# A change to a kernel

A Trainium2 kernel in raw Bass. Each change is traced through the code before it is run; then its result is given, and at the end why.

## The inputs

From the reference program:

~~~python
kernel_name = 'mk_gnn_preln_d2_gnn_r8_b230d1'
~~~

The reference program's inputs, by name, type and shape:

~~~text
x: float32 [6250, 256]
src: int32 [100000]
dst: int32 [100000]
edge_type_64: int32 [100000]
L0_gnn_w_in: float32 [256, 256]
L0_gnn_b_in: float32 [256]
L0_gnn_ln1_g: float32 [2, 256]
L0_gnn_ln1_b: float32 [2, 256]
L0_gnn_ln2_g: float32 [2, 256]
L0_gnn_ln2_b: float32 [2, 256]
L0_gnn_wq: float32 [2, 256, 256]
L0_gnn_bq: float32 [2, 256]
L0_gnn_wk: float32 [2, 256, 256]
L0_gnn_bk: float32 [2, 256]
L0_gnn_wv: float32 [2, 256, 256]
L0_gnn_bv: float32 [2, 256]
L0_gnn_wo: float32 [2, 256, 256]
L0_gnn_bo: float32 [2, 256]
L0_gnn_w1: float32 [2, 256, 1024]
L0_gnn_b1: float32 [2, 1024]
L0_gnn_w2: float32 [2, 1024, 256]
L0_gnn_b2: float32 [2, 256]
L1_gnn_query_emb: float32 [256]
L1_gnn_Wq: float32 [256, 256]
L1_gnn_bq: float32 [256]
L1_gnn_Wk: float32 [256, 256]
L1_gnn_bk: float32 [256]
L1_gnn_Wv: float32 [256, 256]
L1_gnn_bv: float32 [256]
L1_gnn_rel_w: float32 [64, 64]
L1_gnn_Wo: float32 [256, 256]
L1_gnn_bo: float32 [256]
L1_gnn_gamma: float32 [256]
L1_gnn_beta: float32 [256]
~~~

## The kernel

This version passes the check below. Parts that the changes do not touch are left out, as marked.

~~~python
from contextlib import ExitStack, nullcontext
import numpy as np
import concourse.bass as bass
from concourse import mybir
F32 = mybir.dt.float32
I32 = mybir.dt.int32
BF16 = mybir.dt.bfloat16
ALU = mybir.AluOpType
ACT = mybir.ActivationFunctionType
AX_X = mybir.AxisListType.X
P = 128
N = 6250
E = 100000
D = 256
F = 1024
NB = -(-N // P)
NPAD = NB * P
KD = D // P
KF = F // P
EP = -(-E // P)
EPAD = EP * P
CH = 4
CPS = 6
W = CH * CPS
KMAX = NB + E // W
# ... lines 26 to 31 stand in the diff
EPS = 1e-5
REC = 5 * D
assert EP == HB * NHB * 2 and NB == 49
HEADS = [8, 8, 4]
RING = 4
SETTLED = []
DEPTH = 3
SCATTER_LAG = 4
def settle(eng):
    eng.sem_inc(SETTLED[0], 1)
class Steps:
    def __init__(self, eng, sem, base=0):
        self.eng, self.sem, self.base, self.n = eng, sem, base, 0
    def __call__(self, ins):
        self.n += 1
        ins.then_inc(self.sem, 1)
        self.eng.wait_ge(self.sem, self.base + self.n)
class Passed:
    def __init__(self, eng, semaphore, by=1):
        self.eng, self.semaphore, self.by = eng, semaphore, by
        self.count = eng.alloc_register()
        eng.reg_mov(self.count, 0)
    def wait(self):
        self.eng.reg_add(self.count, self.count, self.by)
        self.eng.wait_ge(self.semaphore, self.eng.snap(self.count, min_val=1))
def pick(eng, which, do, choices=(0, 1)):
# ... lines 58 to 70 left out
def build(nc, x, src, dst, edge_type_64, w, out):
    with ExitStack() as ctx:
        def sb(name, shape, dt=F32):
            return ctx.enter_context(nc.sbuf_tensor(name, shape, dt))
# ... lines 75 to 87 left out
        rec_dram = [dram(f"rec_dram{l}", [NB, P, REC]) for l in range(3)]
# ... lines 89 to 98 left out
        ident_b = sb("ident_b", [P, P], BF16)
        iota_f = sb("iota_f", [P, P])
        part_f = sb("part_f", [P, 1])
        ones_rows = sb("ones_rows", [3, P], BF16)
        zeros_b = sb("zeros_b", [P, D], BF16)
        node_rank = sb("node_rank", [P, NB + 1, 4], I32)
        has_edge = sb("has_edge", [P, NB])
        no_edge = sb("no_edge", [P, NB])
        block_row = sb("block_row", [1, NB * 2], I32)
# ... lines 108 to 120 stand in the diff
        ln1 = sb("ln1", [P, 2, 2, KD])
        ln2 = sb("ln2", [P, 2, 2, KD])
        query = sb("query", [P, KD])
        gamma = sb("gamma", [P, D])
        beta = sb("beta", [P, D])
        rel = sb("rel", [P, 2 * TYPES])
        rel_rest = sb("rel_rest", [P, 2 * TYPES])
        rel_part = sb("rel_part", [P, 3, 2 * TYPES], BF16)
        rec_in = sb("rec_in", [P, RING, REC])
# ... lines 130 to 132 left out
        meta = sb("meta", [P, 2, 2 * W])
# ... lines 134 to 148 left out
        aggT = sb("aggT", [P, KD, P])
# ... lines 150 to 157 left out
        rs = sb("rs", [P, 2, 2])
        eps_col = sb("eps_col", [P, 1])
        ps_t = pb("ps_t", [P, 512])[:, 0:D].rearrange("p (c n) -> p c n", c=KD)
        ps_t2_w = pb("ps_t2_w", [P, 512])
        ps_t2 = ps_t2_w[:, 0:D].rearrange("p (c n) -> p c n", c=KD)
# ... lines 163 to 172 stand in the diff
        lo_b = carve(EP, BF16)
        hi_b = carve(EP, BF16)
        iota_b = carve(P, BF16)
        oh_lo = [carve(HB * P, BF16).rearrange("p (t n) -> p t n", n=P) for _ in range(2)]
        oh_hi = [carve(HB * NB, BF16).rearrange("p (t n) -> p t n", n=NB) for _ in range(2)]
        EW = EP + W
# ... lines 179 to 192 left out
        before = carve(CLASSES * NB)
# ... lines 194 to 227 left out
        t_winst = [sem(f"t_winst{u}") for u in range(2)]
        t_row = sem("t_row")
        t_w = sem("t_w")
        windows_v = windows.rearrange("(p c t) w -> p c (t w)", p=P, t=HB)
        def bias_load(at, row):
# ... lines 233 to 240 stand in the diff
            (beta[:], w["L1_gnn_beta"].rearrange("(a n) -> a n", a=1).broadcast_to([P, D])),
            (rel[0:TYPES, 0:TYPES], w["L1_gnn_rel_w"]),
            (rel[TYPES:2 * TYPES, TYPES:2 * TYPES], w["L1_gnn_rel_w"]),
        ]
        for l in range(2):
            for c, k in enumerate("qkv"):
# ... lines 247 to 262 left out
        with nc.Block() as block:
            @block.sync
            def _(sp):
                sp.dma_start(dst_i, dst.rearrange("(p t) -> p t", p=P)).then_inc(t_ld, 16)
                for n, a in enumerate((src, edge_type_64)):
                    sp.dma_start(edge_i[:, n * EW:(n + 1) * EW],
                                 bass.AP(tensor=a.tensor, offset=0, ap=[[EP, P], [1, EW]])).then_inc(t_ld_edges, 16)
# ... lines 270 to 299 left out
            def _(act):
                act.wait_ge(t_ld_edges, 32)
                settle(act)
                with act.Fori(0, NHB) as i:
                    for u in range(2):
# ... lines 305 to 307 left out
                        for n in range(2):
                            at = edge_i[:, bass.ds(n * EW + (i * 2 + u) * HB, 1)]
                            at = bass.AP(tensor=at.tensor, offset=at.offset, ap=[at.ap[0], [1, HB], [1, W]])
# ... lines 311 to 313 left out
            def _(pe):
# ... lines 315 to 317 left out
                with pe.Fori(0, NHB) as i:
                    for u in range(2):
                        pe.wait_ge(t_oh, i * 2 + u + 2)
                        for t in range(HB):
                            mm = nc.tensor.matmul(ps_w[:, 0:NB], oh_lo[u][:, t, :], oh_hi[u][:, t, :], start=False,
# ... lines 323 to 338 left out
            def _(dve):
# ... lines 340 to 365 left out
                with dve.Fori(0, NHB) as i:
                    for u in range(2):
                        with dve.If(i >= 1):
                            counted.wait()
                            settle(dve)
                        at = bass.ds((i * 2 + u) * HB, HB)
# ... lines 372 to 374 left out
                        nc.vector.tensor_tensor(
                            oh_hi[u], iota_b[:, 0:NB].unsqueeze(1).broadcast_to([P, HB, NB]),
                            hi_b[:, at].unsqueeze(2).broadcast_to([P, HB, NB]), ALU.is_equal).then_inc(t_oh, 1)
                dve.wait_ge(t_hist, NHB * 2)
                nc.vector.tensor_copy(deg, ps_w[:, 0:NB]).then_inc(t_deg, 1)
# ... lines 380 to 387 left out
                nc.vector.tensor_tensor(member_v, cls.unsqueeze(1).broadcast_to([P, CLASSES, NB]),
                                        cls_iota.unsqueeze(2).broadcast_to([P, CLASSES, NB]),
                                        ALU.is_equal).then_inc(t_member, 1)
                dve.wait_ge(t_member, 1)
                for g in range(GR):
                    dve.wait_ge(t_grp, g + 1)
                    nc.vector.tensor_copy(before[:, g * GC:(g + 1) * GC], ps_big[:, 0, 0:GC])
                    nc.vector.tensor_copy(count[:, g * GC:(g + 1) * GC], ps_big[:, 1, 0:GC]).then_inc(t_grpcopied, 1)
# ... lines 396 to 421 left out
                nc.vector.tensor_scalar(no_edge[:], deg_rank, 0.0, None, ALU.is_equal).then_inc(t_degr, 1)
# ... lines 423 to 431 left out
                ceil_div(b0[:, 3:4], b0[:, 2:3], CPS)
                step(nc.vector.tensor_scalar(b0[:, 4:5], b0[:, 3:4], -1.0, -float(CPS), ALU.add, ALU.mult))
                step(nc.vector.tensor_tensor(b0[:, 4:5], b0[:, 4:5], b0[:, 2:3], ALU.add))
                nc.vector.tensor_copy(bt_out[0:NB, 0:1], b0[:, 4:5])
                nc.vector.tensor_scalar(bt_out[0:NB, 1:2], b0[:, 3:4], 1.0, None, ALU.subtract).then_inc(t_bt, 1)
                step(nc.vector.tensor_scalar(rel_rest[:], rel[:], 0.2, None, ALU.mult))
                for n in range(3):
# ... lines 439 to 444 stand in the diff
                self.eng = eng
                self.chunks = eng.alloc_register()
                self.rounds = eng.alloc_register()
                eng.reg_mov(self.chunks, 0)
                eng.reg_mov(self.rounds, 0)
            def next(self, b):
                def word(c, lo, hi):
                    sl = slice(2 * b + c, 2 * b + c + 1) if isinstance(b, int) else bass.ds(2 * b + c, 1)
                    return self.eng.value_load(block_row[0:1, sl], min_val=lo, max_val=hi)
                last, earlier = word(0, 1, CPS), word(1, 0, KMAX)
                before = [self.eng.snap(reg, min_val=0, max_val=most)
                          for reg, most in ((self.chunks, KMAX * CPS), (self.rounds, KMAX))]
                self.eng.reg_add(self.chunks, self.chunks, earlier * CPS + last)
                self.eng.reg_add(self.rounds, self.rounds, earlier + 1)
                return last, before[0], earlier, before[1]
        def round_number(k):
            return nc.s_assert_within(k, 0, KMAX - 1, skip_runtime_bounds_check_because="a block has a round per W edges of its fullest node at most")
        def one(parity):
            return slice(parity, parity + 1) if isinstance(parity, int) else bass.ds(parity, 1)
        def flat(ap):
            return ap.rearrange("p a n -> p (a n)")
        def stats(step, n, of, done):
# ... lines 467 to 469 left out
            nc.vector.bn_aggr(mv[:, n, :], bns[:, n, :]).then_inc(done, 1)
        def deviation(n, done):
            nc.scalar.activation(sd[:, n:n + 1], mv[:, n, 1:2], ACT.Sqrt, bias=eps_col[:]).then_inc(done, 1)
        def scales(step, n, done):
            step(nc.vector.reciprocal(rs[:, n, 0:1], sd[:, n:n + 1]))
            nc.vector.tensor_scalar(rs[:, n, 1:2], mv[:, n, 0:1], rs[:, n, 0:1], -1.0, ALU.mult,
                                    ALU.mult).then_inc(done, 1)
        def transposes(to, of, done):
            for c in range(KD):
                mm = nc.tensor.transpose(to[:, c, :], of[:, c * P:(c + 1) * P], ident[:])
            mm.then_inc(done, 1)
        def bias(to, at):
            nc.tensor.matmul(to, ones_rows[:], bias_parts[:, at:at + to.shape[-1]], start=True, stop=False)
        def project(to, ofT, wt, at, cols=(0, D)):
            a, z = cols
            bias(to, at + a)
            for c in range(KD):
                mm = nc.tensor.matmul(to, ofT[:, c, :], wt[:, c, a:z], start=False, stop=(c == KD - 1))
            return mm
        def project_qkv(l, ofT, done):
            project(ps_qk, ofT, w_qkv[l], B_QKV + 3 * l * D, (0, 2 * D))
            project(ps_v[:, 0:D], ofT, w_qkv[l], B_QKV + 3 * l * D, (2 * D, 3 * D)).then_inc(done, 1)
# ... lines 492 to 508 left out
        def part(b, a, z):
            return flat(rec_in[:, one(b % RING), a * D:z * D])
        def exists(b):
            return not isinstance(b, int) or 0 <= b < NB
        with nc.Block() as block:
            @block.sync
            def _(sp):
                blocks = Blocks(sp)
                with sp.Fori(0, NB) as b:
                    _, _, earlier, before_b = blocks.next(b)
                    with sp.Fori(0, earlier + 1) as j:
                        k = round_number(before_b + j)
                        sp.wait_ge(p_slot, k + 1)
                        sp.dma_start(slot_index[bass.ds(k, 1)].rearrange("a p w -> p (a w)"),
                                     flat(idx[:, one(k % 2), :])).then_inc(p_slotst, 16)
                        sp.dma_start(slot_meta[bass.ds(k, 1)].rearrange("a p w -> p (a w)"),
                                     flat(meta[:, one(k % 2), :])).then_inc(p_slotst, 16)
# ... lines 526 to 528 left out
            def _(pool):
# ... lines 530 to 564 left out
                blocks = Blocks(pool)
# ... lines 566 to 580 left out
            def _(dve):
# ... lines 582 to 659 left out
                blocks = Blocks(dve)
# ... lines 661 to 670 left out
            def _(act):
                def record(b):
                    act.wait_ge(p_qkv, b + 1)
                    nc.scalar.copy(part(b, 0, 2), ps_qk)
                    nc.scalar.copy(part(b, 2, 3), ps_v[:, 0:D]).then_inc(p_rec, 1)
# ... lines 676 to 679 left out
                    act.dma_start(rec_dram[0][one(b)].rearrange("a p n -> p (a n)"), part(b, 0, 5)).then_inc(p_recst, 16)
                def iteration(b):
# ... lines 682 to 687 left out
                    if exists(b):
                        act.wait_ge(p_rsa, b + 1)
                        nc.scalar.activation(xna[:], part(b, 4, 5), ACT.Relu, scale=rs[:, 0, 0:1],
                                             bias=rs[:, 0, 1:2]).then_inc(p_xna, 1)
                    if exists(b - 1):
                        act.wait_ge(p_rsb, b)
                        nc.scalar.activation(xnb[:], part(b - 1, 3, 4), ACT.Identity, scale=rs[:, 1, 0:1],
                                             bias=rs[:, 1, 1:2]).then_inc(p_xnb, 1)
                    if exists(b):
                        act.wait_ge(p_ta, b + 1)
                        nc.scalar.copy(xnaT[:], ps_t).then_inc(p_taT, 1)
                    if exists(b - 1):
                        act.wait_ge(p_tb, b)
                        for c in range(KD):
                            ins = nc.scalar.activation(xnbT[:, c, :], ps_t2[:, c, :], ACT.Identity,
                                                       scale=ln1[:, 0, 0, c:c + 1], bias=ln1[:, 0, 1, c:c + 1])
# ... lines 704 to 713 left out
            def _(pe):
                def iteration(b):
# ... lines 716 to 721 left out
                    if exists(b):
                        pe.wait_ge(p_taT, b + 1)
                        project(ps_w[:, 0:D], xnaT, w_in, B_IN).then_inc(p_h, 1)
# ... lines 725 to 730 left out
                iteration(0)
                iteration(1)
                with pe.Fori(2, NB) as b:
                    iteration(b)
                iteration(NB)
# ... lines 736 to 742 stand in the diff
        for l in range(3):
            H = HEADS[l]
            DH = D // H
            scale = 1.0 / float(np.sqrt(DH))
            typed = l == 2
# ... lines 748 to 754 left out
            scw = sc[:, 0:W * H]
            smw = sm[:, 0:(W + 1) * H]
            exw = ex[:, 0:(W + 1) * H]
            chunks = kv[:].rearrange("p (r s) d -> p r s d", s=CH)
            def last_round(counts):
# ... lines 760 to 771 stand in the diff
                    with eng.Fori(0, earlier) as j:
                        do(round_number(rounds_before + j), chunks_before + j * CPS, CPS)
                    eng.nop()
            with nc.Block() as block:
# ... lines 776 to 786 stand in the diff
                            with sp.If(k >= 2):
                                arrived.wait()
                                settle(sp)
                            with sp.If(k >= 1):
                                sp.wait_ge(s["idx"], 16 * k)
                                settle(sp)
                            sp.dma_start(flat(idx[:, one(k % 2), :]),
                                         slot_index[bass.ds(k, 1)].rearrange("a p w -> p (a w)")).then_inc(s["idx"], 16)
                            with sp.If(k >= 2):
                                scored.wait()
                                settle(sp)
                            with sp.If(k >= 1):
                                sp.wait_ge(s["meta"], 16 * k)
# ... lines 800 to 813 stand in the diff
                    scattered = Passed(pool, s["scat"], 16)
                    def scatter(par):
                        def do(u):
                            if typed:
                                to, of = out, rec_out[:, u, 0:D]
# ... lines 819 to 823 left out
                        recorded.wait()
                        settle(pool)
                        pick(pool, par, do)
                        scattered.wait()
# ... lines 828 to 843 left out
                    blocks = Blocks(pool)
                    with pool.Fori(0, NB) as b:
                        counts = blocks.next(b)
                        def gathers(k, _, filled):
                            pool.wait_ge(s["idx"], 16 * (k + 1))
                            settle(pool)
                            with pool.If(k >= 2):
                                summed.wait()
                                settle(pool)
                            pick(pool, k % 2, lambda u: gather_round(u, k, filled))
                        earlier_rounds(pool, counts, gathers)
                        gathers(*last_round(counts))
                        with pool.If(b >= SCATTER_LAG):
                            scatter(b % 2)
                    for b in range(NB - SCATTER_LAG, NB):
# ... lines 859 to 877 stand in the diff
                        q = flat(rec_in[:, one(b % RING), 0:D]).unsqueeze(1).broadcast_to([P, CH, D])
                        for u in range(2):
                            dve.reg_add(sent[u], sent[u], ((k + 1 + u) % 2) * (filled * (16 * CH)))
                        for u in range(2):
# ... lines 882 to 894 stand in the diff
                                dve.wait_ge(s["relk"], chunk0 + c + 1)
                            at = chunk_of(k, c, 0)
                            nc.vector.tensor_tensor(at, at, q, ALU.mult).then_inc(s["mul"], 1)
                        def head_sums(c):
                            dve.wait_ge(s["mul"], chunk0 + c + 1)
                            if typed:
# ... lines 901 to 912 left out
                        with dve.If(filled > 1) if not isinstance(filled, int) else nullcontext():
                            with dve.Fori(1, filled) as c:
                                if typed:
                                    products(c - 1)
                                    add_relation(c)
                                else:
                                    products(c)
                                head_sums(c - 1)
                            dve.nop()
# ... lines 922 to 929 stand in the diff
                        nc.vector.tensor_copy(smw[:, W * H:], mrun[:, 0:H])
                        step(nc.vector.tensor_tensor(smw[:, 0:W * H].rearrange("p (s h) -> p s h", h=H),
                                                     scw.rearrange("p (s h) -> p s h", h=H), cap, ALU.min))
                        step(nc.vector.tensor_reduce(mrun[:, 0:H], smw.rearrange("p (s h) -> p h s", h=H), AX_X,
                                                     ALU.max))
                        view = smw.rearrange("p (s h) -> p s h", h=H)
                        nc.vector.tensor_tensor(view, view, mrun[:, 0:H].unsqueeze(1).broadcast_to([P, W + 1, H]),
                                                ALU.subtract).then_inc(s["to_exp"], 1)
# ... lines 938 to 947 left out
                    def weigh(k, chunk0, filled):
                        with dve.Fori(0, filled) as c:
                            at = chunk_of(k, c, 1).rearrange("p s (h d) -> p s h d", h=H)
                            wt = exw[:, bass.ds(c * (CH * H), CH * H)].rearrange("p (s h) -> p s h", h=H)
                            nc.vector.tensor_tensor(at, at, wt.unsqueeze(3).broadcast_to([P, CH, H, DH]),
                                                    ALU.mult).then_inc(s["weighted"], 1)
                        dve.nop()
                    def start(b):
                        dve.wait_ge(s["rec"], 16 * (b + 1))
# ... lines 957 to 967 left out
                        step = Steps(dve, s["norm"], b * 2)
# ... lines 969 to 975 left out
                    def finish(b, rounds):
# ... lines 977 to 980 left out
                        if typed:
                            ins.then_inc(s["mixed"], 1)
                            dve.wait_ge(s["mixed"], b + 1)
# ... lines 984 to 987 left out
                    def residual(b):
                        step = Steps(dve, s["residual"], b * 2)
# ... lines 990 to 994 left out
                    def second(b):
                        step = Steps(dve, s["second"], b * (1 if typed else 2))
                        x_in = flat(rec_in[:, one(b % RING), 4 * D:5 * D])
                        to = rec_out[:, one(b % 2), :]
                        if not isinstance(b, int) or b >= 2:
                            scattered.wait()
                            if not typed:
                                stored.wait()
                            settle(dve)
                        nc.vector.tensor_copy(scatter_to[:, one(b % 2)], flat(node_rank[:, one(b), 0:1]))
                        if typed:
                            dve.wait_ge(s["xn1"], b + 1)
                            step(nc.vector.tensor_tensor(xna[:], xna[:], gamma[:], ALU.mult))
                            nc.vector.tensor_tensor(xnb[:], beta[:], x_in, ALU.add).then_inc(s["outx"], 1)
                            dve.wait_ge(s["outx"], b + 1)
                            nc.vector.tensor_tensor(flat(to[:, :, 0:D]), xna[:], xnb[:], ALU.add).then_inc(s["recq"], 1)
                            return
                        dve.wait_ge(s["f2"], b + 1)
# ... lines 1013 to 1016 left out
                        else:
                            step(nc.vector.tensor_tensor(h1[:], h1[:], ps_w[:, D:2 * D], ALU.add))
                            x1 = flat(to[:, :, 4 * D:5 * D])
                            nc.vector.tensor_tensor(x1, h1[:], x_in, ALU.add).then_inc(s["outx"], 1)
                            dve.wait_ge(s["outx"], b + 1)
                            stats(step, 1, x1, s["var2"])
                    def scales1(b):
                        dve.wait_ge(s["sd1"], b + 1)
                        scales(Steps(dve, s["scale1"], b), 0, s["rs1"])
                    def scales2(b):
                        dve.wait_ge(s["sd2"], b + 1)
                        scales(Steps(dve, s["scale2"], b), 1, s["rs2"])
                    def iteration(b):
                        def second_part():
                            if exists(b - 2):
                                second(b - 2)
                        if exists(b):
                            counts = blocks.next(b)
                            k, chunk0, filled = last_round(counts)
                            start(b)
                            def finish_last():
                                if exists(b - 1):
# ... lines 1039 to 1064 stand in the diff
                                    finish_last()
                            scores(b, k, chunk0, filled, finish_late if late else lambda: None)
                            second_part()
                            maxima(last, k, chunk0, filled)
                        else:
# ... lines 1070 to 1088 left out
                    blocks = Blocks(dve)
                    iterate(dve, iteration, DEPTH + 1)
                @block.scalar
                def _(act):
                    def sum_out(k):
                        act.wait_ge(s["summed"], k + 1)
                        nc.scalar.copy(acc[:], ps_acc[:, 0:D]).then_inc(s["acc"], 1)
                    def turn_sums(b):
                        act.wait_ge(s["aggT"], b + 1)
                        nc.scalar.copy(aggT[:], ps_t).then_inc(s["aggTs"], 1)
# ... lines 1099 to 1109 stand in the diff
                            act.wait_ge(s["agg"], b)
                            settle(act)
                        if typed:
                            nc.scalar.copy(acc[:], zeros_b[:]).then_inc(s["acc"], 1)
                        else:
                            nc.scalar.copy(acc[:], flat(rec_in[:, one(b % RING), 2 * D:3 * D])).then_inc(s["acc"], 1)
                    def feed_forward(b):
                        act.wait_ge(s["xT1"], b + 1)
                        for c in range(KD):
                            ins = nc.scalar.activation(xnaT[:, c, :], ps_t[:, c, :], ACT.Identity,
                                                       scale=ln2[:, l, 0, c:c + 1], bias=ln2[:, l, 1, c:c + 1])
                        ins.then_inc(s["xTs1"], 1)
                    def hidden(b):
                        for f in range(KF):
                            act.wait_ge(s["f1"], b * 2 + f // 4 + 1)
                            nc.scalar.activation(gT[:, f, :], ps_big[:, f // 4, (f % 4) * P:(f % 4 + 1) * P], ACT.Gelu,
                                                 bias=b_1[:, l, f:f + 1]).then_inc(s["g"], 1)
                    def normed1(b):
                        act.wait_ge(s["rs1"], b + 1)
                        nc.scalar.activation(xna[:], h1[:], ACT.Identity, scale=rs[:, 0, 0:1],
                                             bias=rs[:, 0, 1:2]).then_inc(s["xn1"], 1)
                    def normed2(b):
                        to = rec_out[:, one(b % 2), :]
                        act.wait_ge(s["rs2"], b + 1)
                        if l == 0:
                            nc.scalar.activation(xnb[:], flat(to[:, :, 3 * D:4 * D]), ACT.Identity,
                                                 scale=rs[:, 1, 0:1], bias=rs[:, 1, 1:2]).then_inc(s["xn2"], 1)
                            nc.scalar.copy(flat(to[:, :, 4 * D:5 * D]), flat(rec_in[:, one(b % RING), 4 * D:5 * D]))
                        else:
                            nc.scalar.activation(xnb[:], flat(to[:, :, 4 * D:5 * D]), ACT.Relu,
                                                 scale=rs[:, 1, 0:1], bias=rs[:, 1, 1:2]).then_inc(s["xn2"], 1)
                            act.wait_ge(s["xn2"], b + 1)
                            nc.scalar.copy(flat(to[:, :, 3 * D:4 * D]), xnb[:])
                    def turn_normed(b):
                        act.wait_ge(s["xT2"], b + 1)
                        for c in range(KD):
                            if l == 0:
                                ins = nc.scalar.activation(xnbT[:, c, :], ps_t2[:, c, :], ACT.Identity,
                                                           scale=ln1[:, 1, 0, c:c + 1], bias=ln1[:, 1, 1, c:c + 1])
                            else:
                                ins = nc.scalar.activation(xnbT[:, c, :], ps_t2[:, c, :], ACT.Identity,
                                                           bias=query[:, c:c + 1])
                        ins.then_inc(s["xTs2"], 1)
                    def record(b):
                        to = rec_out[:, one(b % 2), :]
                        act.wait_ge(s["qkv"], b + 1)
                        nc.scalar.copy(flat(to[:, :, 0:2 * D]), ps_qk)
                        nc.scalar.copy(flat(to[:, :, 2 * D:3 * D]), ps_v[:, 0:D]).then_inc(s["recq"], 1)
                        act.wait_ge(s["recq"], b + 1)
# ... lines 1159 to 1161 left out
                        act.dma_start(rec_dram[l + 1][one(b)].rearrange("a p n -> p (a n)"),
                                      flat(to)).then_inc(s["recst"], 16)
                    def iteration(b):
# ... lines 1165 to 1170 left out
                        if exists(b):
                            counts = blocks.next(b)
                            k, chunk0, filled = last_round(counts)
                            start(b)
                        if exists(b - 1):
                            turn_sums(b - 1)
# ... lines 1177 to 1188 stand in the diff
                            deviation(1, s["sd2"])
                        if exists(b - 1):
                            act.wait_ge(s["var1"], b)
                            deviation(0, s["sd1"])
                        if exists(b - 2) and not typed:
                            normed2(b - 2)
                        if exists(b - 1):
                            normed1(b - 1)
                        if exists(b - 3) and not typed:
                            record(b - 3)
# ... lines 1199 to 1204 stand in the diff
                        settle(act)
                @block.tensor
                def _(pe):
                    def sums(k, chunk0, filled):
                        pe.wait_ge(s["scaled"], k + 1)
                        nc.tensor.matmul(ps_acc[:, 0:D], ident[:], acc_scaled[:], start=True, stop=False,
                                         skip_group_check=True)
                        with pe.Fori(0, filled) as c:
                            pe.wait_ge(s["weighted"], chunk0 + c + 1)
                            at = chunks[:, one((k % 2) * CPS + c), :, D:2 * D]
                            for slot in range(CH):
                                nc.tensor.matmul(ps_acc[:, 0:D], ident[:], at[:, :, slot, :].rearrange(
# ... lines 1217 to 1242 stand in the diff
                    def project_sums(b):
                        pe.wait_ge(s["aggTs"], b + 1)
                        project(ps_t2_w[:, D:2 * D], aggT, w_o[l], B_O + l * D).then_inc(s["w"], 1)
                    def turn_hidden(b):
                        pe.wait_ge(s["xn1"], b + 1)
                        transposes(ps_t, xna, s["xT1"])
                    def feed_forward(b):
                        pe.wait_ge(s["xTs1"], b + 1)
                        if l == 1:
                            pe.wait_ge(s["wload"], 32)
                            settle(pe)
                        for f in range(KF):
                            to = ps_big[:, f // 4, (f % 4) * P:(f % 4 + 1) * P]
                            for c in range(KD):
                                mm = nc.tensor.matmul(to, w_1[:, c, f * P:(f + 1) * P], xnaT[:, c, :],
                                                      start=(c == 0), stop=(c == KD - 1))
                            if f % 4 == 3:
                                mm.then_inc(s["f1"], 1)
                    def feed_out(b):
                        to = ps_w[:, D:2 * D]
                        bias(to, B_2 + l * D)
                        for f in range(KF):
                            pe.wait_ge(s["g"], b * KF + f + 1)
                            mm = nc.tensor.matmul(to, gT[:, f, :], w_2[:, f, :], start=False, stop=(f == KF - 1))
                        mm.then_inc(s["f2"], 1)
                    def turn_normed(b):
                        pe.wait_ge(s["xn2"], b + 1)
                        transposes(ps_t2, xnb, s["xT2"])
                    def next_qkv(b):
                        pe.wait_ge(s["xTs2"], b + 1)
                        if not isinstance(b, int) or b:
                            pe.wait_ge(s["recq"], b)
                            settle(pe)
                        project_qkv(l + 1, xnbT, s["qkv"])
                    def iteration(b):
# ... lines 1278 to 1287 left out
                        if exists(b - 3) and not typed:
                            pe.wait_ge(s["xTs2"], b - 2)
                            settle(pe)
                        if exists(b - 1):
                            project_sums(b - 1)
                        if exists(b - 3) and not typed:
                            next_qkv(b - 3)
                        if exists(b):
                            counts = blocks.next(b)
# ... lines 1297 to 1311 stand in the diff
    "L0_gnn_w_in", "L0_gnn_b_in", "L0_gnn_ln1_g", "L0_gnn_ln1_b", "L0_gnn_ln2_g", "L0_gnn_ln2_b", "L0_gnn_wq",
    "L0_gnn_bq", "L0_gnn_wk", "L0_gnn_bk", "L0_gnn_wv", "L0_gnn_bv", "L0_gnn_wo", "L0_gnn_bo", "L0_gnn_w1",
    "L0_gnn_b1", "L0_gnn_w2", "L0_gnn_b2", "L1_gnn_query_emb", "L1_gnn_Wq", "L1_gnn_bq", "L1_gnn_Wk", "L1_gnn_bk",
    "L1_gnn_Wv", "L1_gnn_bv", "L1_gnn_rel_w", "L1_gnn_Wo", "L1_gnn_bo", "L1_gnn_gamma", "L1_gnn_beta",
# ... lines 1316 to 1338 left out
~~~

## The check

Each version is built for the chip and then run in the instruction-level simulator with its race detector on. The run must end, and the outputs must be finite and agree with the reference within bounds. A version can fail by a data race, a semaphore race, a deadlock, NaN or inf, wrong values, a read of memory that it has not written, or a refusal by the build. The simulator fills memory that was never written with NaN and refuses most reads of bytes that still belong to an earlier tile.

## Change 1, to the kernel above

~~~diff
--- before.py
+++ after.py
@@ -26,6 +26,7 @@
 HB = 17
 NHB = EP // HB // 2
 TYPES = 64
+GROUPS = W * TYPES // 512
 CLASSES = 64
 SKIP = 8191
 BIG = 3e38
@@ -108,13 +109,17 @@
         shared = sb("shared", [P, KF * P])
         w_in = shared[:, 0:KD * D].rearrange("p (c n) -> p c n", c=KD)
         gT = shared[:].rearrange("p (f n) -> p f n", f=KF)
-        onehot = shared[:, 0:CPS * CH * TYPES // 2].bitcast(BF16).rearrange("p (c n) -> p c n", c=CPS)
-        onehotT = shared[:, CPS * CH * TYPES // 2:CPS * CH * TYPES // 2 + P].bitcast(BF16).rearrange(
-            "p (c n) -> p c n", c=2)
+        onehotT = shared[:, 0:W * TYPES // 2].bitcast(BF16).rearrange("p (g n) -> p g n", g=GROUPS)
+        typesT = shared[0:W, W * TYPES // 2:W * TYPES // 2 + P // 2].bitcast(BF16)
         w_qkv = [sb(f"w_qkv{l}", [P, KD, 3 * D]) for l in range(3)]
         w_o = [sb(f"w_o{l}", [P, KD, D]) for l in range(3)]
-        w_1 = sb("w_1", [P, KD, F])
-        w_2 = sb("w_2", [P, KF, D])
+        w_ffn = sb("w_ffn", [P, 2, KD * F])
+        w_1 = w_ffn[:, 0, :].rearrange("p (c n) -> p c n", c=KD)
+        w_2 = w_ffn[:, 1, :].rearrange("p (f n) -> p f n", f=KF)
+        rel_rows = w_ffn[:, :, 0:W * TYPES]
+        select = sb("select", [W, W * TYPES], BF16)
+        types = sb("types", [P, W], BF16)
+        minus_type = sb("minus_type", [P, 1])
         B_IN, B_QKV, B_O, B_2, B_ALL = 0, D, 10 * D, 13 * D, 15 * D
         bias_parts = sb("bias_parts", [3, B_ALL], BF16)
         b_1 = sb("b_1", [P, 2, KF])
@@ -163,10 +168,11 @@
         ps_w = pb("ps_w", [P, 512])
         ps_acc = pb("ps_acc", [P, 512])
         ps_big = pb("ps_big", [P, 2, 512])
-        ps_rel = ps_big[:, :, 0:CH * TYPES]
         ps_qk = pb("ps_qk", [P, 512])[:]
         ps_v = pb("ps_v", [P, 512])
-        ps_oh = ps_v[:, 0:P].bitcast(BF16).rearrange("p (c n) -> p c n", c=2)
+        ps_types = ps_t2_w[0:W, 0:P // 2].bitcast(BF16)
+        ps_pairs = [ps_w[:], ps_v[:], ps_qk]
+        ps_rel = [ps_big[:, 0, :], ps_big[:, 1, :], ps_w[:]]
         dst_i = carve(EP, I32)
         lo_i = carve(EP, I32)
         hi_i = carve(EP, I32)
@@ -233,8 +239,8 @@
             return bias_rest[:, at:at + D], row.rearrange("(a n) -> a n", a=1).broadcast_to([3, D])
         loads = [
             (w_in, w["L0_gnn_w_in"].rearrange("(c p) n -> p c n", p=P)),
-            (w_1[:], w["L0_gnn_w1"][0].rearrange("(c p) n -> p c n", p=P)),
-            (w_2[:], w["L0_gnn_w2"][0].rearrange("(c p) n -> p c n", p=P)),
+            (w_1, w["L0_gnn_w1"][0].rearrange("(c p) n -> p c n", p=P)),
+            (w_2, w["L0_gnn_w2"][0].rearrange("(c p) n -> p c n", p=P)),
             bias_load(B_IN, w["L0_gnn_b_in"]),
             (query[:], w["L1_gnn_query_emb"].rearrange("(c p) -> p c", p=P)),
             (gamma[:], w["L1_gnn_gamma"].rearrange("(a n) -> a n", a=1).broadcast_to([P, D])),
@@ -439,6 +445,11 @@
                     step(nc.vector.tensor_copy(rel_part[:, n, :], rel_rest[:]))
                     step(nc.vector.tensor_tensor(rel_rest[:], rel_rest[:], rel_part[:, n, :], ALU.subtract))
                 nc.vector.tensor_scalar(query[:], query[:], 0.1, None, ALU.mult)
+                nc.vector.tensor_scalar(select[:].rearrange("p (s n) -> p s n", n=TYPES),
+                                        iota_f[0:W, 0:W].unsqueeze(2).broadcast_to([W, W, TYPES]), part_f[0:W], None,
+                                        ALU.is_equal)
+                step(nc.vector.tensor_scalar(minus_type[:], part_f[:], float(TYPES), float(TYPES), ALU.is_ge, ALU.mult))
+                nc.vector.tensor_tensor(minus_type[:], minus_type[:], part_f[:], ALU.subtract)
                 nc.vector.memset(sc[:], 0.0)
         class Blocks:
             def __init__(self, eng):
@@ -736,7 +747,7 @@
         moved_by_dma = ("idx", "meta", "kv0", "kv1", "rec", "recst", "scat", "wload")
         between = {name: sem(name) for name in (
             "mul", "score", "relk", "to_exp", "exped", "scaled", "weighted", "summed", "acc", "agg", "round", "start",
-            "norm", "residual", "second", "scale1", "scale2", "aggT", "aggTs", "w", "var1", "sd1", "var2", "sd2", "rs1", "xn1", "xT1", "xTs1", "f1", "g", "f2", "rs2", "xn2", "xT2", "xTs2", "qkv", "recq", "oh", "ohT", "ohTs", "relp", "outx", "mixed", "last",
+            "norm", "residual", "second", "scale1", "scale2", "aggT", "aggTs", "w", "var1", "sd1", "var2", "sd2", "rs1", "xn1", "xT1", "xTs1", "f1", "g", "f2", "rs2", "xn2", "xT2", "xTs2", "qkv", "recq", "types", "typesT", "typesTs", "pairs", "away", "onehot", "relp", "relrow", "outx", "mixed", "last",
             "arrived")}
         numbers = sorted(handle.num for handle in between.values())
         assert numbers[-1] - numbers[0] == len(numbers) - 1
@@ -760,12 +771,17 @@
                 last, chunks_before, earlier, rounds_before = counts
                 return (round_number(rounds_before + earlier), chunks_before + earlier * CPS, last)
             def iterate(eng, iteration, peeled=DEPTH):
+                whole = NB - 1 if typed else NB
                 for b in range(peeled):
                     iteration(b)
-                with eng.Fori(peeled, NB) as b:
+                with eng.Fori(peeled, whole) as b:
                     iteration(b)
-                for b in range(NB, NB + DEPTH):
+                for b in range(whole, NB + DEPTH):
                     iteration(b)
+            def last_block(b):
+                return isinstance(b, int) and b == NB - 1
+            def next_round(k):
+                return round_number(k + 1)
             def earlier_rounds(eng, counts, do):
                 _, chunks_before, earlier, rounds_before = counts
                 with eng.If(earlier > 0):
@@ -776,11 +792,19 @@
                 @block.sync
                 def _(sp):
                     if l == 1:
-                        sp.dma_start(w_1[:], w["L0_gnn_w1"][1].rearrange("(c p) n -> p c n", p=P)).then_inc(s["wload"], 16)
-                        sp.dma_start(w_2[:], w["L0_gnn_w2"][1].rearrange("(c p) n -> p c n", p=P)).then_inc(s["wload"], 16)
+                        sp.dma_start(w_1, w["L0_gnn_w1"][1].rearrange("(c p) n -> p c n", p=P)).then_inc(s["wload"], 16)
+                        sp.dma_start(w_2, w["L0_gnn_w2"][1].rearrange("(c p) n -> p c n", p=P)).then_inc(s["wload"], 16)
                     arrived, scored, done = (Passed(sp, s[name]) for name in ("arrived", "scaled", "recq"))
                     blocks = Blocks(sp)
                     with sp.Fori(0, NB) as b:
+                        with sp.If(b >= RING):
+                            done.wait()
+                            settle(sp)
+                        with sp.If(b >= 1):
+                            sp.wait_ge(s["rec"], 16 * b)
+                            settle(sp)
+                        sp.dma_start(flat(rec_in[:, one(b % RING), :]),
+                                     rec_dram[l][bass.ds(b, 1)].rearrange("a p n -> p (a n)")).then_inc(s["rec"], 16)
                         _, _, earlier, rounds_before = blocks.next(b)
                         with sp.Fori(0, earlier + 1) as j:
                             k = round_number(rounds_before + j)
@@ -800,14 +824,6 @@
                                 settle(sp)
                             sp.dma_start(flat(meta[:, one(k % 2), :]),
                                          slot_meta[bass.ds(k, 1)].rearrange("a p w -> p (a w)")).then_inc(s["meta"], 16)
-                        with sp.If(b >= RING):
-                            done.wait()
-                            settle(sp)
-                        with sp.If(b >= 1):
-                            sp.wait_ge(s["rec"], 16 * b)
-                            settle(sp)
-                        sp.dma_start(flat(rec_in[:, one(b % RING), :]),
-                                     rec_dram[l][bass.ds(b, 1)].rearrange("a p n -> p (a n)")).then_inc(s["rec"], 16)
                 @block.gpsimd
                 def _(pool):
                     summed, recorded = Passed(pool, s["summed"]), Passed(pool, s["recq"])
@@ -859,19 +875,6 @@
                         scatter(b % 2)
                 @block.vector
                 def _(dve):
-                    def rel_onehots(k, chunk0, filled):
-                        types = flat(meta[:, one(k % 2), W:2 * W])
-                        dve.wait_ge(s["meta"], 16 * (k + 1))
-                        settle(dve)
-                        with dve.Fori(0, filled) as c:
-                            at = types_slice(types, c)
-                            nc.vector.tensor_tensor(
-                                onehot[:, one(c), :].rearrange("p a (s n) -> p (a s) n", n=TYPES),
-                                iota_f[:, 0:TYPES].unsqueeze(1).broadcast_to([P, CH, TYPES]),
-                                at.unsqueeze(2).broadcast_to([P, CH, TYPES]), ALU.is_equal).then_inc(s["oh"], 1)
-                        dve.nop()
-                    def types_slice(types, c):
-                        return types[:, bass.ds(c * CH, CH)]
                     def chunk_of(k, c, z):
                         return chunks[:, one((k % 2) * CPS + c), :, z * D:(z + 1) * D].rearrange("p a s d -> p (a s) d")
                     def scores(b, k, chunk0, filled, meanwhile=lambda: None):
@@ -882,13 +885,15 @@
                             dve.wait_ge(kv_sem[u], dve.snap(sent[u], min_val=0))
                             settle(dve)
                         nc.vector.memset(prod[:, 0:1], 0.0).then_inc(s["arrived"], 1)
-                        if not typed:
+                        if typed:
+                            dve.wait_ge(s["relrow"], GROUPS * (k + 1))
+                            settle(dve)
+                        else:
                             dve.wait_ge(s["meta"], 16 * (k + 1))
                         def add_relation(c):
-                            dve.wait_ge(s["relp"], chunk0 + c + 1)
                             at = chunk_of(k, c, 0).rearrange("p s (h d) -> p s h d", h=H)
                             nc.vector.tensor_tensor(
-                                at, at, rel_of(chunk0 + c).unsqueeze(2).broadcast_to([P, CH, H, DH]),
+                                at, at, rel_of(k, c).unsqueeze(2).broadcast_to([P, CH, H, DH]),
                                 ALU.add).then_inc(s["relk"], 1)
                         def products(c):
                             if typed:
@@ -922,8 +927,10 @@
                         if typed:
                             products(filled - 1)
                         head_sums(filled - 1)
-                    def rel_of(chunk):
-                        return ps_rel[:, one(chunk % 2), :].rearrange("p a (s d) -> p (a s) d", d=TYPES)
+                    def rel_of(k, c):
+                        at = slice(c * CH * TYPES, (c + 1) * CH * TYPES) if isinstance(c, int) else bass.ds(
+                            c * (CH * TYPES), CH * TYPES)
+                        return rel_rows[:, one(k % 2), at].rearrange("p a (s d) -> p (a s) d", d=TYPES)
                     def maxima(step, k, chunk0, filled):
                         dve.wait_ge(s["score"], chunk0 + filled)
                         cap = flat(meta[:, one(k % 2), 0:W]).unsqueeze(2).broadcast_to([P, W, H])
@@ -1039,26 +1046,20 @@
                                     finish(b - 1, counts[3])
                             def whole(k, chunk0, filled):
                                 extra = Steps(dve, s["round"], dve.snap(extras, min_val=0))
-                                if typed:
-                                    rel_onehots(k, chunk0, filled)
                                 scores(b, k, chunk0, filled)
                                 maxima(extra, k, chunk0, filled)
                                 rescale(extra, b, k)
                                 weigh(k, chunk0, filled)
                                 dve.reg_add(extras, extras, 4)
-                            late = exists(b - 1) and not typed
+                            late = exists(b - 1)
                             earlier = counts[2]
                             if late:
                                 settle(dve)
                                 with dve.If(earlier > 0):
                                     finish_last()
-                            elif exists(b - 1):
-                                finish_last()
                             settle(dve)
                             earlier_rounds(dve, counts, whole)
                             last = Steps(dve, s["last"], b * 4)
-                            if typed:
-                                rel_onehots(k, chunk0, filled)
                             def finish_late():
                                 settle(dve)
                                 with dve.If(earlier == 0):
@@ -1099,11 +1100,30 @@
                     def exp_round(k):
                         act.wait_ge(s["to_exp"], k + 1)
                         nc.scalar.activation(exw, smw, ACT.Exp, scale=scale).then_inc(s["exped"], 1)
-                    def onehots(chunk0, filled):
-                        with act.Fori(0, filled) as c:
-                            act.wait_ge(s["ohT"], chunk0 + c + 1)
-                            nc.scalar.copy(onehotT, ps_oh).then_inc(s["ohTs"], 1)
-                        act.nop()
+                    def relation_rows(k):
+                        act.wait_ge(s["meta"], 16 * (k + 1))
+                        settle(act)
+                        nc.scalar.copy(types[:], flat(meta[:, one(k % 2), W:2 * W])).then_inc(s["types"], 1)
+                        act.wait_ge(s["typesT"], k + 1)
+                        nc.scalar.copy(typesT, ps_types).then_inc(s["typesTs"], 1)
+                        def away(g):
+                            act.wait_ge(s["pairs"], k * GROUPS + g + 1)
+                            nc.scalar.activation(onehotT[:, g, :], ps_pairs[g], ACT.Abs,
+                                                 bias=minus_type[:]).then_inc(s["away"], 1)
+                        def matched(g):
+                            act.wait_ge(s["away"], k * GROUPS + g + 1)
+                            nc.scalar.activation(onehotT[:, g, :], onehotT[:, g, :], ACT.Relu, scale=-1.0,
+                                                 bias=1.0).then_inc(s["onehot"], 1)
+                        away(0)
+                        away(1)
+                        matched(0)
+                        away(2)
+                        matched(1)
+                        matched(2)
+                        for g in range(GROUPS):
+                            act.wait_ge(s["relp"], k * GROUPS + g + 1)
+                            nc.scalar.copy(flat(rel_rows[:, one(k % 2), g * 512:(g + 1) * 512]),
+                                           ps_rel[g]).then_inc(s["relrow"], 1)
                     def start(b):
                         act.wait_ge(s["rec"], 16 * (b + 1))
                         if not isinstance(b, int) or b:
@@ -1177,12 +1197,12 @@
                         if exists(b):
                             def whole(k, chunk0, filled):
                                 if typed:
-                                    onehots(chunk0, filled)
+                                    relation_rows(next_round(k))
                                 exp_round(k)
                                 sum_out(k)
                             earlier_rounds(act, counts, whole)
-                            if typed:
-                                onehots(chunk0, filled)
+                            if typed and not last_block(b):
+                                relation_rows(next_round(k))
                             exp_round(k)
                         if exists(b - 2) and not typed:
                             act.wait_ge(s["var2"], b - 1)
@@ -1199,6 +1219,8 @@
                         if exists(b):
                             sum_out(k)
                     blocks = Blocks(act)
+                    if typed:
+                        relation_rows(0)
                     iterate(act, iteration)
                     if not typed:
                         act.wait_ge(s["recst"], 16 * NB)
@@ -1217,26 +1239,26 @@
                                     "p a d -> p (a d)"), start=False, stop=False, skip_group_check=True)
                         nc.tensor.matmul(ps_acc[:, 0:32], ident_b[:], zeros_b[:, 0:32], start=False, stop=True,
                                          skip_group_check=True).then_inc(s["summed"], 1)
-                    def relations(chunk0, filled):
-                        with pe.Fori(0, filled) as c:
-                            n = chunk0 + c
-                            pe.wait_ge(s["oh"], n + 1)
-                            for pair in range(2):
-                                mm = nc.tensor.transpose(ps_oh[:, pair, :],
-                                                         flat(onehot[:, one(c), pair * P:(pair + 1) * P]), ident_b[:])
-                            mm.then_inc(s["ohT"], 1)
-                            pe.wait_ge(s["ohTs"], n + 1)
-                            settle(pe)
-                            with pe.If(n >= 2):
-                                read.wait()
-                                settle(pe)
-                            for pair in range(2):
+                    def relation_rows(k):
+                        pe.wait_ge(s["types"], k + 1)
+                        nc.tensor.transpose(ps_types, types[:], ident_b[:]).then_inc(s["typesT"], 1)
+                        if not isinstance(k, int):
+                            pe.wait_ge(s["relrow"], GROUPS * k)
+                        pe.wait_ge(s["typesTs"], k + 1)
+                        for g in range(GROUPS):
+                            for pair in range(4):
+                                at = (g * 4 + pair) * P
+                                mm = nc.tensor.matmul(ps_pairs[g][:, pair * P:(pair + 1) * P], select[:, at:at + P],
+                                                      typesT, start=True, stop=True)
+                            mm.then_inc(s["pairs"], 1)
+                        for g in range(GROUPS):
+                            pe.wait_ge(s["onehot"], k * GROUPS + g + 1)
+                            for pair in range(4):
                                 for part in range(3):
-                                    mm = nc.tensor.matmul(
-                                        flat(ps_rel[:, one(n % 2), pair * P:(pair + 1) * P]), onehotT[:, pair, :],
-                                        rel_part[:, part, :], start=(part == 0), stop=(part == 2))
+                                    mm = nc.tensor.matmul(ps_rel[g][:, pair * P:(pair + 1) * P],
+                                                          onehotT[:, g, pair * P:(pair + 1) * P], rel_part[:, part, :],
+                                                          start=(part == 0), stop=(part == 2))
                             mm.then_inc(s["relp"], 1)
-                        pe.nop()
                     def turn_sums(b):
                         pe.wait_ge(s["agg"], b + 1)
                         transposes(ps_t, agg, s["aggT"])
@@ -1297,15 +1319,15 @@
                             k, chunk0, filled = last_round(counts)
                             def whole(k, chunk0, filled):
                                 if typed:
-                                    relations(chunk0, filled)
+                                    relation_rows(next_round(k))
                                 sums(k, chunk0, filled)
                             earlier_rounds(pe, counts, whole)
-                            if typed:
-                                relations(chunk0, filled)
+                            if typed and not last_block(b):
+                                relation_rows(next_round(k))
                             sums(k, chunk0, filled)
+                    blocks = Blocks(pe)
                     if typed:
-                        read = Passed(pe, s["relk"])
-                    blocks = Blocks(pe)
+                        relation_rows(0)
                     iterate(pe, iteration)
         return locals()
 _WEIGHTS = [
~~~

### Trace

1. Hunks in order.
 - GROUPS = 24*64//512 = 3.
 - `shared` is recut: onehotT takes columns 0:768 as bf16 [P,3,512], and typesT takes 768:832 on 24 partitions.
 - w_ffn [P,2,2048] holds w_1 and w_2. rel_rows is columns 0:1536 of each half. New: select, types, minus_type.
 - PSUM: ps_types lies in ps_t2_w columns 0:64. ps_pairs are ps_w, ps_v, ps_qk. ps_rel are the two banks of ps_big, then ps_w.
 - Setup fills select and minus_type.
 - Semaphores oh, ohT, ohTs go. types, typesT, typesTs, pairs, away, onehot, relrow come.
 - `iterate` peels block 48 for the typed layer.
 - SP loads rec before the rounds of its block.
 - DVE drops the one-hots, waits on relrow, and finishes late in the typed layer too.
 - ACT and PE get relation_rows, one round ahead.

2. Values. select[w, s*64+n] is 1 when s equals w. With K=24 and M=128, ps_pairs[m, node] is the type of slot m//64 of that pair. minus_type is 64 minus m for m >= 64, else -m, so Abs gives |type - m%64|, and Relu(1 - that) is the one-hot. Integers below 64 are exact in bf16. The `step` orders the two minus_type instructions. The values hold.

3. Shapes. A pair group is 4*128 = 512 fp32, one bank. The types transpose gives 24 partitions by 128 bf16, an even dense run. w_ffn is the former w_1 plus w_2, 16 KiB. New SBUF is about 3.1 KB (3072+48+4). typesT ends at column 832 of 1024. All legal on the printed lines.

4. Does rel_rows get overwritten too early? ACT writes slot (k+1)%2 while on round k, and the last reader was DVE's add_relation of round k-1. ACT has already passed exp_round(k-1), `act.wait_ge(s["to_exp"], k + 1)` with k-1 in it, and to_exp follows those scores. Closed. Layer 1's feed-forward weights sit in the same bytes, but in an earlier Block.

5. Are onehotT, typesT and types reused safely? For round k+1 ACT has already waited on all of round k's relp, pairs and typesT. For ps_big and ps_w, PE runs `pe.wait_ge(s["relrow"], GROUPS * k)`: 3 at k=1, 6 at k=2. ps_rel[2] shares ps_w with ps_pairs[0], but its matmul waits for onehot 3k+3, which ACT posts after away(0). These banks are ordered.

6. Is meta covered now that the typed DVE does not wait on it? ACT waits meta 16*(k+1), then the chain ends in relrow, on which DVE waits. Meta k+2 is loaded only after scaled(k), later still. Closed.

7. Deadlock from looking ahead? In iteration b-1 ACT needs meta of block b's first round, so SP must pass rec(b), which needs recq >= b-3, that is second(b-4), done in DVE iteration b-2. At b=4 this is second(0), in iteration 2. Its xn1(0) comes from ACT iteration 1. The idx and meta of round k+1 need arrived and scaled of round k-1, both already produced. For rounds: the prologue makes 0, every round makes its successor, and block 48's last round makes none, by `not last_block(b)`. The late finish(b-1) sits in scores(b), whose relrow was made in iteration b-1, so start(b)'s agg wait is met. No cycle.

8. ps_types is in bank ps_t2_w. Who else uses that bank in the typed layer? `project(ps_t2_w[:, D:2 * D], aggT, ...).then_inc(s["w"], 1)` fills columns 256:512 for block b-1 in PE iteration b. The consumer of w is in left-out lines, but it feeds h1, `residual` has Steps on dve, and no printed ACT line reads that output. The residual read by DVE therefore comes after w = b.

9. What orders that DVE read against the next transpose? PE in iteration b: project_sums(b-1), then blocks.next, then relation_rows(next_round(k)). Its first lines are `pe.wait_ge(s["types"], k + 1)` and `nc.tensor.transpose(ps_types, ...)`, and the relrow wait stands after the transpose. ACT in iteration b: turn_sums(b-1), then relation_rows at once, whose types copy waits only on meta. Take b=10 with one round: ACT posts aggTs = 10, copies types and increments it; PE runs project_sums(9), raises w to 10 and immediately transposes into the same bank. DVE, released by w = 10, reads columns 256:512 with nothing behind which PE waits. Deviation for b-1 on ACT comes after relation_rows, so it gives no order either.

10. Are the disjoint columns enough? By the Trainium skill's PSUM page, two engines on one bank and 32-partition quadrant collide whether or not the bytes differ, and reads against reads count. The transpose writes quadrant 0, partitions 0-23; the DVE read spans 128 partitions. ACT's `nc.scalar.copy(typesT, ps_types)` collides with the same read. The untyped layers guard this bank: PE waits `s["xTs2"], b - 2` before project_sums, though ps_t2 and the w half are disjoint columns. The typed path has no wait before the types transpose that covers this DVE read.

11. Could the PE-to-ACT pair on this bank be at fault as well? PE waits typesTs before going on, so the next project_sums cannot meet ACT's copy. That pair closes.

12. Weighing: arithmetic, slot reuse and progress hold. The fault met is the unordered access to bank ps_t2_w between PE's types transpose (or ACT's copy) and DVE's read of the projected sums, from block 1 of the typed layer on. The reader's line is left out, which leaves some doubt. The forecast is a data race by PSUM bank.

Verdict before the run: it fails with a data race (chance of passing: 36 in 100).

### Result

The version failed with a data race.

~~~text
PsumBankConflict: PSUM bank conflict (core 0): PE WRITE(ps_t2_w) and the earlier DVE READ(ps_t2_w) both use PSUM bank 1, partitions 0-31, and nothing orders them: the earlier instruction is DVE instruction #5017 and engine PE is only synchronized with DVE instructions through #5008.
Prior Instruction I-12663 : DVE TensorTensor wait:S[w]>=1 out=[dt.float32@h1_set:[[256, 128], [1, 256]]] in=[dt.float32@rec_in_set+768:[[5120, 128], [1, 256]], dt.float32@ps_t2_w_set+256:[[512, 128], [1, 256]]] op=AluOpType.add  update:S[residual]++1
Current Instruction I-16211 :  PE Matmult wait:S[types]>=R[PE_tmp_16208] out=[dt.bfloat16@ps_t2_w_set:[[1024, 24], [1, 128]]] in=[dt.bfloat16@ident_b_set:[[128, 128], [1, 128]], dt.bfloat16@types_set:[[24, 128], [1, 24]]] start_tensor_calc=True stop_tensor_calc=True is_transpose=True tile_size=(128, 32) tile_position=(0, 0)  update:S[typesT]++1
~~~

## Trying a fix

Steps 8 to 10 found this fault. The message ties it to bank 1: PE's I-16211 writes `ps_types` after waiting only on S[types], while DVE's #5017 adds from ps_t2_w column 256, and PE is synchronized only through #5008. The transpose needs a bank that DVE leaves alone.

~~~diff
--- before.py
+++ after.py
@@ -171,5 +171,5 @@
         ps_qk = pb("ps_qk", [P, 512])[:]
         ps_v = pb("ps_v", [P, 512])
-        ps_types = ps_t2_w[0:W, 0:P // 2].bitcast(BF16)
+        ps_types = ps_v[0:W, 0:P // 2].bitcast(BF16)
         ps_pairs = [ps_w[:], ps_v[:], ps_qk]
         ps_rel = [ps_big[:, 0, :], ps_big[:, 1, :], ps_w[:]]
~~~

No printed DVE line of the typed layer touches `ps_v`. Its next transpose waits on types, which ACT raises after `away(1)` has read the bank, and `ps_pairs[1]` is written only after typesTs. No wait or PSUM space is added, so no cycle can arise. What remains is a left-out user of `ps_v`, or a second fault hidden so far, such as the later place of `finish` or the peeled block 48. Passing is likelier. Chance of passing: 82 in 100.

The patched version passed the check.

The run confirms that the bank conflict is gone, and the check found no second fault behind it; the patched version was not run on a chip. The move cures the fault and gives up neither the one-round lookahead nor PSUM space. A wait for DVE's `residual` before the types copy and transpose would be another place to mend, but its position in DVE's iteration is left out, so a deadlock there could not be excluded.

## Why change 1 failed

The deciding rule, from the message and the Trainium skill's PSUM page, is that two engines need an order per bank and 32-partition quadrant, whatever the columns. Before the change, `ps_oh` lay in `ps_v`, so the typed layer's turned one-hots never entered the bank of the projected sums.

On a chip, overlap of a TensorE write with a VectorE read of one bank and quadrant raises PSUM_COLLISION and mostly returns wrong data, by that page; not run.

The trace in hindsight. Steps 8 to 10 decided it, and they hold. Step 9's example recounts: at b=10, `aggTs` and `w` are both 10. The run met the pair one block into the typed layer, as step 12 placed it.

Step 8 inferred the reader from left-out lines, and the message settles that doubt.

Step 10's second pair, ACT's `nc.scalar.copy(typesT, ps_types)` against the DVE read, is not named by the message; it is likely, not run. The patched version does not have it, since both transpose and copy leave that bank.

To carry over. When a change places a new PSUM tile in a bank that another engine already uses, list every reader and writer of that bank by 32-partition quadrant, whatever the columns, and find what orders each pair that shares a quadrant, for the new write and for the new tile's reads alike. If the other engine's access comes first, what orders the pair must stand before the new access rather than after it; if it comes later, what orders the pair must stand before that access.
